# Bigger chunks and loads, with the sign masks written over the input ring through a second SBUF tensor; load, count and buffer planning rewritten to match

A Trainium2 kernel in raw Bass, reviewed for correctness before it was run.

## The reference

~~~python
import numpy as np
import jax
import jax.numpy as jnp
def _softmax(x, axis=-1):
    return jax.nn.softmax(x, axis=axis)
def _gelu(x):
    return jax.nn.gelu(x, approximate=True)
def _silu(x):
    return jax.nn.silu(x)
def _sigmoid(x):
    return jax.nn.sigmoid(x)
def _layernorm(x, axis=-1, eps=1e-05):
    m = jnp.mean(x, axis=axis, keepdims=True)
    v = jnp.var(x, axis=axis, keepdims=True)
    return (x - m) / jnp.sqrt(v + eps)
def _scatter_add(tgt, idx, src, axis=0):
    return tgt.at[idx].add(src)
def _segment_sum(src, seg, n):
    return jax.ops.segment_sum(src, seg, n)
kernel_name = 'mk_rec_standalone_d1_rec_r8_ec5f32'
def setup_inputs(seed: int=0):
    np.random.seed(seed)
    _w = jnp.asarray
    def _rec_inputs():
        import jax
        import jax.numpy as jnp
        _rk = jax.random.key(seed)
        r_x0 = jax.random.bernoulli(jax.random.fold_in(_rk, 1), 1e-05, (1024, 12500)).astype(jnp.float32)
        r_x1 = jax.random.bernoulli(jax.random.fold_in(_rk, 2), 2e-05, (1024, 6250)).astype(jnp.float32)
        r_x2 = jax.random.bernoulli(jax.random.fold_in(_rk, 3), 5e-05, (1024, 2500)).astype(jnp.float32)
        r_x3 = jax.random.bernoulli(jax.random.fold_in(_rk, 4), 0.0001, (1024, 1250)).astype(jnp.float32)
        r_x4 = jax.random.bernoulli(jax.random.fold_in(_rk, 5), 0.0002, (1024, 625)).astype(jnp.float32)
        r_x5 = jax.random.bernoulli(jax.random.fold_in(_rk, 6), 0.0005, (1024, 250)).astype(jnp.float32)
        r_x6 = jax.random.bernoulli(jax.random.fold_in(_rk, 7), 0.001, (1024, 1000)).astype(jnp.float32)
        r_x7 = jax.random.bernoulli(jax.random.fold_in(_rk, 8), 0.002, (1024, 500)).astype(jnp.float32)
        r_x8 = jax.random.bernoulli(jax.random.fold_in(_rk, 9), 0.005, (1024, 200)).astype(jnp.float32)
        r_x9 = jax.random.bernoulli(jax.random.fold_in(_rk, 10), 0.01, (1024, 100)).astype(jnp.float32)
        return (r_x0, r_x1, r_x2, r_x3, r_x4, r_x5, r_x6, r_x7, r_x8, r_x9)
    r_x0, r_x1, r_x2, r_x3, r_x4, r_x5, r_x6, r_x7, r_x8, r_x9 = _rec_inputs()
    def _L0_rec_setup():
        import jax, jax.numpy as jnp
        import numpy as np
        VOCABS = [12500, 6250, 2500, 1250, 625, 250, 1000, 500, 200, 100]
        BATCH = 1024
        EMB_DIM = 64
        key = jax.random.key(seed)
        inp = {}
        for i, v in enumerate(VOCABS):
            key, k_idx, k_w = jax.random.split(key, 3)
            idx = jax.random.randint(k_idx, (BATCH,), 0, v)
            inp[f'x{i}'] = jax.nn.one_hot(idx, v, dtype=jnp.float32)
            inp[f'w{i}'] = jax.random.normal(k_w, (v, EMB_DIM), dtype=jnp.float32) * 0.05
        return inp
    _L0_rec_all = _L0_rec_setup()
    _L0_rec_in = {k: v for k, v in _L0_rec_all.items() if k in ('w0', 'w1', 'w2', 'w3', 'w4', 'w5', 'w6', 'w7', 'w8', 'w9')}
    del _L0_rec_all
    return {'r_x0': r_x0, 'r_x1': r_x1, 'r_x2': r_x2, 'r_x3': r_x3, 'r_x4': r_x4, 'r_x5': r_x5, 'r_x6': r_x6, 'r_x7': r_x7, 'r_x8': r_x8, 'r_x9': r_x9, 'L0_rec_w0': _L0_rec_in['w0'], 'L0_rec_w1': _L0_rec_in['w1'], 'L0_rec_w2': _L0_rec_in['w2'], 'L0_rec_w3': _L0_rec_in['w3'], 'L0_rec_w4': _L0_rec_in['w4'], 'L0_rec_w5': _L0_rec_in['w5'], 'L0_rec_w6': _L0_rec_in['w6'], 'L0_rec_w7': _L0_rec_in['w7'], 'L0_rec_w8': _L0_rec_in['w8'], 'L0_rec_w9': _L0_rec_in['w9']}
def reference(r_x0, r_x1, r_x2, r_x3, r_x4, r_x5, r_x6, r_x7, r_x8, r_x9, L0_rec_w0, L0_rec_w1, L0_rec_w2, L0_rec_w3, L0_rec_w4, L0_rec_w5, L0_rec_w6, L0_rec_w7, L0_rec_w8, L0_rec_w9):
    import jax
    import jax.numpy as jnp
    def _L0_rec_ref(x0, x1, x2, x3, x4, x5, x6, x7, x8, x9, w0, w1, w2, w3, w4, w5, w6, w7, w8, w9):
        import jax, jax.numpy as jnp
        import numpy as np
        VOCABS = [12500, 6250, 2500, 1250, 625, 250, 1000, 500, 200, 100]
        BATCH = 1024
        EMB_DIM = 64
        xs = [x0, x1, x2, x3, x4, x5, x6, x7, x8, x9]
        ws = [w0, w1, w2, w3, w4, w5, w6, w7, w8, w9]
        embs = [jnp.dot(x, w) for x, w in zip(xs, ws)]
        emb_sum = embs[0]
        q_emb = jnp.dot(xs[0] ** 2, ws[0] ** 2)
        for i in range(1, len(xs)):
            emb_sum = emb_sum + embs[i]
            q_emb = q_emb + jnp.dot(xs[i] ** 2, ws[i] ** 2)
        fm_ans = 0.5 * (emb_sum ** 2 - q_emb)
        return jnp.concatenate([fm_ans] + embs, axis=-1)
    y = _L0_rec_ref(r_x0, r_x1, r_x2, r_x3, r_x4, r_x5, r_x6, r_x7, r_x8, r_x9, L0_rec_w0, L0_rec_w1, L0_rec_w2, L0_rec_w3, L0_rec_w4, L0_rec_w5, L0_rec_w6, L0_rec_w7, L0_rec_w8, L0_rec_w9)
    return y
_drawn_inputs = setup_inputs
def setup_inputs(seed=0):
    import zlib
    import numpy as np
    out = dict(_drawn_inputs(seed))
    spreads = {}
    factors = {}
    for name, (base, spread) in spreads.items():
        noise = np.random.default_rng([zlib.crc32(name.encode()), seed]).standard_normal(out[name].shape)
        drawn = base * np.exp(spread * noise) if base else spread * noise
        out[name] = jnp.asarray(drawn.astype(out[name].dtype))
    for name, factor in factors.items():
        out[name] = (out[name] * factor).astype(out[name].dtype)
    return out
~~~

## The kernel before

This version passed the check below.

~~~python
from contextlib import ExitStack
import concourse.bass as bass
from concourse import mybir
ALU = mybir.AluOpType
ACT = mybir.ActivationFunctionType
F32 = mybir.dt.float32
F32R = mybir.dt.float32r
U32 = mybir.dt.uint32
U8 = mybir.dt.uint8
BF16 = mybir.dt.bfloat16
I32 = mybir.dt.int32
P = 128
D = 64
BATCH = 1024
NB = BATCH // P
HALF = BATCH // 2
VOCABS = [12500, 6250, 2500, 1250, 625, 250, 1000, 500, 200, 100]
NT = len(VOCABS)
TILES = [-(-v // P) for v in VOCABS]
TAIL = [-(-(v - P * (tiles - 1)) // 16) * 16 if tiles > 1 else P for v, tiles in zip(VOCABS, TILES)]
H = "halves"
FULL = [2, 2, 2, 2]
ORDER = [
    (8, [[1, 1]]),
    (9, [[1]]),
    (5, [[1, 1]]),
    (4, [[2, 2, 1]]),
    (7, [[2, 1, 1]]),
    (3, [[2, 2, 2], [2, 1, 1]]),
    (1, [FULL] * 6 + [[1]]),
    (6, [[2, 2, 2, 1, 1]]),
    (0, [FULL] * 12 + [[1, 1]]),
    (2, [FULL, [2, 1, 1, 1, 1], [1, 1, 1, 1, H]]),
]
LAST = ORDER[-1][0]
CHUNK = max(FULL)
GROUP = sum(FULL)
LOAD = 4
RING = 20
LANDS = 16
SETS = 5
WHOLES = 3
PAIRS = 4
AHEAD = 3
COPY_AFTER, TURN_AFTER, TAKE_AFTER = 1, 2, 4
PROBE = 1.0 + 2.0 ** -20
class Chunk:
    def __init__(self, k, table, tile, n, at, half=None):
        self.k, self.table, self.tile, self.n, self.at = k, table, tile, n, at
        self.halves = (0, 1) if half is None else (half,)
        self.first, self.width = (half or 0) * HALF, len(self.halves) * HALF
        self.tail = tile + n == TILES[table]
        self.group = self.count = None
class Load:
    def __init__(self, i, table, tile, n, first, width, at):
        self.i, self.table, self.tile, self.n, self.at = i, table, tile, n, at
        self.first, self.width, self.length = first, width, n * width
        self.tail = tile + n == TILES[table]
        self.land, self.turn = i % LANDS, i // LANDS
class Count:
    def __init__(self, c, loads, chunks):
        self.c, self.loads, self.chunks = c, loads, chunks
        self.at, self.length = loads[0].at, sum(load.length for load in loads)
        for chunk in chunks:
            chunk.count = self
class Group:
    def __init__(self, g, place, table, tile, sizes, k):
        self.g, self.place, self.table, self.tile = g, place, table, tile
        self.whole, self.pair = g % WHOLES, g % PAIRS
        self.chunks, at = [], 0
        for n in sizes:
            if n == H:
                n = 2
                for half in range(2):
                    self.chunks.append(Chunk(k + len(self.chunks), table, tile + at, 1, at, half))
            else:
                self.chunks.append(Chunk(k + len(self.chunks), table, tile + at, n, at))
            at += n
        for chunk in self.chunks:
            chunk.group = self
        self.tiles, self.end = at, k + len(self.chunks)
        self.before = P - TAIL[table] if tile + at == TILES[table] > 1 else 0
        self.loads = 1 + (self.tiles > 1) + 1 if self.before else 1
def plan():
    groups, k = [], 0
    for n, (table, lists) in enumerate(ORDER):
        tile = 0
        for sizes in lists:
            groups.append(Group(len(groups), n, table, tile, sizes, k))
            k, tile = groups[-1].end, tile + groups[-1].tiles
        assert tile == TILES[table] and lists[-1][-1] == (H if table == LAST else 1)
    return groups
GROUPS = plan()
CHUNKS = [chunk for group in GROUPS for chunk in group.chunks]
NGROUPS, NCHUNKS = len(GROUPS), len(CHUNKS)
def plan_counts():
    lists = []
    for group in GROUPS:
        joined = []
        for chunk in group.chunks:
            most = 2 if group.table == LAST else LOAD
            if joined and (chunk.tail or sum(c.n for c in joined) + chunk.n > most or
                           len(chunk.halves) < len(joined[0].halves)):
                lists.append(joined)
                joined = []
            joined.append(chunk)
        lists.append(joined)
    loads, counts, at = [], [], 0
    for chunks in lists:
        one = chunks[0]
        if len(one.halves) == 1:
            parts = [(one.tile, 1), (one.tile + 1, 1)]
        elif one.table == LAST:
            parts = [(chunk.tile, chunk.n) for chunk in chunks]
        else:
            parts = [(one.tile, sum(chunk.n for chunk in chunks))]
        length = sum(n for _, n in parts) * BATCH
        at = 0 if at + length > RING * BATCH else at
        own = []
        for first in range(0, BATCH, one.width):
            for i, (tile, n) in enumerate(parts):
                here = at + first + sum(m for _, m in parts[:i]) * BATCH
                own.append(Load(len(loads) + len(own), one.table, tile, n, first, one.width, here))
        at += length
        counts.append(Count(len(counts), own, chunks))
        place = own[0].at
        for chunk in chunks:
            chunk.place, place = place, place + chunk.n * chunk.width
            chunk.load = max((load for load in own if load.at < place), key=lambda load: load.at)
        for load in own:
            load.count = counts[-1]
        loads += own
    counts[-1].loads.sort(key=lambda load: load.at)
    for load in loads:
        had = [other.count for other in loads[:load.i] if other.land == load.land or
               other.at < load.at + load.length and load.at < other.at + other.length]
        load.free = max([count.c + 1 for count in had] + [0])
    return loads, counts
LOADS, COUNTS = plan_counts()
FINAL = COUNTS.pop()
NCOUNTS = len(COUNTS)
BEGIN = [min(g.chunks[0].k for g in GROUPS if g.place == n) for n in range(NT)]
END = [max(g.end for g in GROUPS if g.place == n) for n in range(NT)]
W_LOADS = [sum(other.loads for other in GROUPS[:group.g + 1] if other.whole == group.whole)
           for group in GROUPS]
FLAG_MAX = P * sum(TILES) * BATCH
def due(k, after):
    return [n for n in range(NT - 1) if min(END[n] - 1 + after, NCHUNKS - 1) == k]
def rec_kernel(nc, xs, ws, out):
    x_dram = [x[0:P * (n - 1)].rearrange("(p t) b -> p (t b)", p=P) if n > 1 else None
              for n, x in zip(TILES, xs)]
    x_end = [x[max(P * (n - 2) + rows, 0):P * (n - 1) + rows] for n, rows, x in zip(TILES, TAIL, xs)]
    w_dram = [w.rearrange("(p t) d -> p (t d)", p=P) for w in ws]
    with ExitStack() as ctx:
        def sb(name, shape, dt):
            return ctx.enter_context(nc.sbuf_tensor(name, shape, dt))
        def sem(name):
            return ctx.enter_context(nc.semaphore(name))
        sums = ctx.enter_context(nc.psum_tensor("sums", [P, NB, 512], F32))
        x_ring = sb("x_ring", [P, RING * BATCH], F32)
        is_set = [sb(f"is_set{i}", [P, CHUNK * BATCH], F32R) for i in range(SETS)]
        is_one = [sb(f"is_one{i}", [P, LOAD * BATCH], U8) for i in range(2)]
        one_counts = sb("one_counts", [P, NCOUNTS], F32)
        set_counts = sb("set_counts", [P, NCHUNKS + 1], F32)
        one_sum = sb("one_sum", [P, 1], F32)
        set_sum = sb("set_sum", [P, 1], F32)
        odd_sum = sb("odd_sum", [P, 1], F32)
        inexact = sb("inexact", [P, 1], F32)
        minus_ones = sb("minus_ones", [P, 1], BF16)
        flag_sum = sb("flag_sum", [1, 1], F32)
        odd_flag = sb("odd_flag", [1, 1], I32)
        ones = sb("ones", [P, 1], F32)
        identity = sb("identity", [P, P], F32)
        probe = sb("probe", [P, 1], F32)
        probe_high = sb("probe_high", [P, 1], F32R)
        whole = [sb(f"whole{i}", [P, 2, GROUP, D], F32) for i in range(WHOLES)]
        high = [sb(f"high{i}", [P, GROUP, 2 * D], F32R) for i in range(PAIRS)]
        low = [sb(f"low{i}", [P, GROUP, 2 * D], F32R) for i in range(PAIRS)]
        turned = [sb(f"turned{i}", [P, BATCH], F32) for i in range(2)]
        total = sb("total", [P, BATCH], F32)
        weight = sb("weight", [P, 1], F32)
        results = sb("results", [P, NT + 1, NB, D], F32)
        w_landed = [sem(f"w_landed{i}") for i in range(WHOLES)]
        x_landed = [sem(f"x_landed{s}") for s in range(LANDS)]
        x_multiplied = sem("x_multiplied")
        ones_counted = sem("ones_counted")
        set_counted = sem("set_counted")
        squared = sem("squared")
        high_ready = sem("high_ready")
        probe_ready = sem("probe_ready")
        parts_ready = sem("parts_ready")
        constants = sem("constants")
        unit_ready = sem("unit_ready")
        sums_copied = sem("sums_copied")
        sums_turned = sem("sums_turned")
        emb_copied = sem("emb_copied")
        added = sem("added")
        total_turned = sem("total_turned")
        total_weighted = sem("total_weighted")
        squared_sum = sem("squared_sum")
        fm_ready = sem("fm_ready")
        sums_counted = sem("sums_counted")
        pieces_ready = sem("pieces_ready")
        half_multiplied = sem("half_multiplied")
        masked = sem("masked")
        flag_added = sem("flag_added")
        odd_summed = sem("odd_summed")
        flag_ready = sem("flag_ready")
        stored = sem("stored")
        gx_landed = sem("gx_landed")
        gw_landed = sem("gw_landed")
        gz_landed = sem("gz_landed")
        gx_ready = sem("gx_ready")
        g_multiplied = sem("g_multiplied")
        g_added = sem("g_added")
        g_chain = sem("g_chain")
        g_done = sem("g_done")
        block = ctx.enter_context(nc.Block())
        def in_ring(at, length):
            return x_ring[:, at:at + length]
        def upper(words):
            return words.bitcast(BF16).rearrange("p (e h) -> p e h", h=2)[:, :, 1]
        def part_of(group, part):
            return part[group.pair][:, 0:group.tiles, :].rearrange("p t (m d) -> p m t d", m=2)
        def summing(n, half):
            return 2 * (n % 2) + half
        def turning(n):
            return sums[:, 4 + n % 2, :].rearrange("p (b d) -> p b d", d=D)
        turned_total = sums[:, 6:8, :].rearrange("p a (b m d) -> p (a b) m d", m=2, d=D)
        last_ones = is_one[NCOUNTS % 2][:, :].bitcast(BF16)
        flag_terms = turned[(NT - 1) % 2][0:1, 0:HALF]
        pieces = results[:, 0, :, :].rearrange("p b d -> p (b d)")[:, 0:6 * D].rearrange(
            "p (i e) -> p i e", i=3)
        halves = (slice(0, NB // 2), slice(NB // 2, NB))
        half_squared = turned[NT % 2][:, 0:NB * D].rearrange("p (b d) -> p b d", d=D)
        g_total = in_ring(2 * BATCH, 2 * NB * D).rearrange("p (b m d) -> p b m d", m=2, d=D)
        g_weights = in_ring(4 * BATCH, 2 * D).rearrange("p (m d) -> p m d", m=2)
        @block.sync
        def _(sp):
            free = 0
            for load in LOADS:
                if load.free > free:
                    free = load.free
                    sp.wait_ge(ones_counted, free)
                    sp.wait_ge(set_counted, COUNTS[free - 1].chunks[-1].k + 1)
                at = load.tile * BATCH + load.first
                sp.dma_start(in_ring(load.at, load.length),
                             x_end[load.table][:, load.first:load.first + load.width] if load.tail else
                             x_dram[load.table][:, at:at + load.length]
                             ).then_inc(x_landed[load.land], 16)
            for n, (t, _) in enumerate(ORDER[:-1]):
                sp.wait_ge(emb_copied, n + 1)
                sp.dma_start(out[t + 1], results[:, t + 1, :, :]).then_inc(stored, 16)
            for half, blocks in enumerate(halves):
                sp.wait_ge(fm_ready, half + 1)
                sp.dma_start(out[0][:, blocks, :], results[:, 0, blocks, :]).then_inc(stored, 16)
            sp.wait_ge(flag_ready, 1)
            odd = sp.value_load(odd_flag[0:1, 0:1], min_val=0, max_val=FLAG_MAX)
            sp.wait_ge(stored, 16 * (NT + 2))
            with sp.If(odd != 0):
                base = zeros = 0
                for t in range(NT):
                    end, rows = TILES[t] - 1, TAIL[t]
                    if end:
                        with sp.Fori(0, end) as i:
                            sp.wait_ge(g_multiplied, base + i + 1)
                            sp.dma_start(in_ring(0, BATCH), x_dram[t][:, bass.ds(i * BATCH, BATCH)]
                                         ).then_inc(gx_landed, 16)
                            sp.dma_start(g_weights[:, 0, :], w_dram[t][:, bass.ds(i * D, D)]
                                         ).then_inc(gw_landed, 16)
                    sp.wait_ge(g_multiplied, base + end + 1)
                    sp.dma_start(in_ring(0, BATCH), x_end[t]).then_inc(gx_landed, 16)
                    w_end, before = w_dram[t][:, end * D:TILES[t] * D], P - rows if end else 0
                    if before:
                        sp.dma_start(g_weights[0:before, 0, :], w_end[rows:P]).then_inc(gz_landed, 16)
                        zeros += 1
                        sp.wait_ge(gz_landed, 16 * zeros)
                    sp.dma_start(g_weights[before:P, 0, :], w_end[0:P - before]).then_inc(gw_landed, 16)
                    base += TILES[t]
                sp.wait_ge(g_done, 1)
                for n in range(NT + 1):
                    sp.dma_start(out[n], results[:, n, :, :]).then_inc(stored, 16)
                sp.wait_ge(stored, 16 * (NT + 2) + 16 * (NT + 1))
        @block.scalar
        def _(act):
            def load_w(group):
                if group.g >= WHOLES:
                    act.wait_ge(parts_ready, group.g - WHOLES + 1)
                at, w, landed = group.tile * D, w_dram[group.table], w_landed[group.whole]
                straight = group.tiles - 1 if group.before else group.tiles
                if straight:
                    act.dma_start(whole[group.whole][:, 0, 0:straight, :], w[:, at:at + straight * D]
                                  ).then_inc(landed, 16)
                if group.before:
                    before, rows = group.before, P - group.before
                    end = whole[group.whole][:, 0, straight, :]
                    w_end = w[:, at + straight * D:at + group.tiles * D]
                    act.dma_start(end[before:P], w_end[0:rows]).then_inc(landed, 16)
                    act.dma_start(end[0:before], w_end[rows:P]).then_inc(landed, 16)
            def square(group):
                act.wait_ge(w_landed[group.whole], 16 * W_LOADS[group.g])
                w = whole[group.whole][:, :, 0:group.tiles, :]
                nc.scalar.activation(w[:, 1], w[:, 0], ACT.Square).then_inc(squared, 1)
            def count_set(chunk):
                act.wait_ge(x_landed[chunk.load.land], 16 * (chunk.load.turn + 1))
                if chunk.k >= SETS:
                    act.wait_ge(x_multiplied, chunk.k - SETS + 1)
                length = chunk.n * chunk.width
                nc.scalar.activation(
                    is_set[chunk.k % SETS][:, 0:length], in_ring(chunk.place, length).bitcast(U32),
                    ACT.Sign, accum_out=set_counts[:, chunk.k:chunk.k + 1]).then_inc(set_counted, 1)
            def copy_sums(n):
                act.wait_ge(x_multiplied, END[n])
                if n >= 2:
                    act.wait_ge(sums_turned, n - 1)
                    act.wait_ge(added, n - 1)
                at = summing(n, 0)
                nc.scalar.activation(turned[n % 2][:, :].rearrange("p (a b) -> p a b", a=2),
                                     sums[:, at:at + 2, :], ACT.Copy).then_inc(sums_copied, 1)
            def copy_emb(n, t):
                act.wait_ge(sums_turned, n + 1)
                nc.scalar.activation(results[:, t + 1, :, :], turning(n), ACT.Copy
                                     ).then_inc(emb_copied, 1)
            for group in GROUPS[:AHEAD]:
                load_w(group)
            act.wait_ge(constants, 8)
            for group in GROUPS[:AHEAD - 1]:
                square(group)
            for group in GROUPS:
                for c, chunk in enumerate(group.chunks):
                    count_set(chunk)
                    if c == min(1, len(group.chunks) - 1):
                        if group.g + AHEAD < NGROUPS:
                            load_w(GROUPS[group.g + AHEAD])
                    if c == min(2, len(group.chunks) - 1) and group.g + AHEAD - 1 < NGROUPS:
                        square(GROUPS[group.g + AHEAD - 1])
                    for n in due(chunk.k, COPY_AFTER):
                        copy_sums(n)
                    for n in due(chunk.k, TAKE_AFTER):
                        copy_emb(n, ORDER[n][0])
            for load in FINAL.loads[2:]:
                act.wait_ge(x_landed[load.land], 16 * (load.turn + 1))
            act.wait_ge(x_multiplied, NCHUNKS - SETS + 1)
            nc.scalar.activation(is_set[NCHUNKS % SETS][:, 0:BATCH],
                                 in_ring(FINAL.at + BATCH, BATCH).bitcast(U32), ACT.Sign,
                                 accum_out=set_counts[:, NCHUNKS:]).then_inc(set_counted, 1)
            n = NT - 1
            act.wait_ge(sums_turned, n)
            for half, blocks in enumerate(halves):
                act.wait_ge(added, n + half + 1)
                nc.scalar.activation(turned[n % 2][:, half * HALF:(half + 1) * HALF],
                                     sums[:, summing(n, half), :], ACT.Copy).then_inc(sums_copied, 1)
                act.wait_ge(total_turned, half + 1)
                nc.scalar.activation(half_squared[:, blocks, :], turned_total[:, blocks, 0, :], ACT.Square,
                                     scale=0.5).then_inc(squared_sum, 1)
            act.wait_ge(sums_turned, NT)
            nc.scalar.activation(results[:, LAST + 1, :, :], turning(n), ACT.Copy).then_inc(emb_copied, 1)
            act.wait_ge(emb_copied, NT)
            act.dma_start(out[LAST + 1], results[:, LAST + 1, :, :]).then_inc(stored, 16)
            act.wait_ge(odd_summed, 1)
            nc.scalar.activation(flag_terms, sums[0:1, summing(NT - 2, 0), :], ACT.Copy,
                                 accum_out=flag_sum[:, :]).then_inc(flag_added, 1)
            act.wait_ge(flag_added, 1)
            nc.scalar.activation(odd_flag[:, :], flag_sum[:, :], ACT.Copy).then_inc(flag_ready, 1)
        @block.gpsimd
        def _(pool):
            pool.wait_ge(constants, 8)
            nc.gpsimd.affine_select(identity[:, :], identity[:, :], [[-1, P]], ALU.is_equal, 0.0, base=0,
                                    channel_multiplier=1).then_inc(unit_ready, 1)
            nc.gpsimd.tensor_copy(probe_high[:, :], probe[:, :]).then_inc(probe_ready, 1)
            def weigh():
                pool.wait_ge(added, NT - 1)
                nc.gpsimd.tensor_scalar(total[:, :], total[:, :], weight[:, 0:1], None, ALU.mult
                                        ).then_inc(total_weighted, 1)
            adds_after = {}
            for n in range(NT - 1):
                ready = min(END[n] - 1 + COPY_AFTER, NCHUNKS - 1)
                at = min(CHUNKS[ready].group.g + AHEAD - 1, NGROUPS - 1)
                adds_after[at] = adds_after.get(at, []) + [n]
            for group in GROUPS:
                g = group.g
                w, first = whole[group.whole][:, :, 0:group.tiles, :], part_of(group, high)
                pool.wait_ge(squared, g + 1)
                if g >= PAIRS:
                    pool.wait_ge(x_multiplied, GROUPS[g - PAIRS].end)
                if g == NGROUPS - 1:
                    nc.gpsimd.tensor_copy(pieces[:, 0, :].rearrange("p (m d) -> p m d", m=2),
                                          whole[group.whole][:, :, group.tiles - 1, :]
                                          ).then_inc(pieces_ready, 1)
                nc.gpsimd.tensor_copy(first, w).then_inc(high_ready, 1)
                pool.wait_ge(high_ready, g + 1)
                nc.gpsimd.tensor_tensor(part_of(group, low), w, first.bitcast(F32),
                                        ALU.subtract).then_inc(parts_ready, 1)
                if g == NGROUPS - 1:
                    for i in range(2):
                        pool.wait_ge(pieces_ready, i + 1)
                        nc.gpsimd.tensor_tensor(pieces[:, i + 1, :], pieces[:, i, :], upper(pieces[:, i, :]),
                                                ALU.subtract).then_inc(pieces_ready, 1)
                for n in adds_after.get(g, []):
                    pool.wait_ge(sums_copied, n + 1)
                    if n:
                        pool.wait_ge(added, n)
                        nc.gpsimd.tensor_tensor(total[:, :], total[:, :], turned[n % 2][:, :], ALU.add
                                                ).then_inc(added, 1)
                    else:
                        nc.gpsimd.tensor_copy(total[:, :], turned[n % 2][:, :]).then_inc(added, 1)
            weigh()
            for half in range(2):
                for load in FINAL.loads[2 * half:2 * half + 2]:
                    pool.wait_ge(x_landed[load.land], 16 * (load.turn + 1))
                pool.wait_ge(ones_counted, NCOUNTS - 1)
                nc.gpsimd.tensor_scalar(last_ones[:, half * BATCH:(half + 1) * BATCH],
                                        in_ring(FINAL.at + half * BATCH, BATCH), 1.0, None, ALU.is_equal
                                        ).then_inc(masked, 1)
        @block.tensor
        def _(pe):
            def multiply(chunk):
                group, n = chunk.group, chunk.group.place
                pe.wait_ge(set_counted, chunk.k + 1)
                if chunk.k == BEGIN[n] and n >= 2:
                    pe.wait_ge(sums_copied, n - 1)
                x = is_set[chunk.k % SETS]
                for t in range(chunk.n):
                    for part in (low, high):
                        w = part[group.pair][:, chunk.at + t, :]
                        first = chunk.k == BEGIN[n] and t == 0 and part is low
                        for half in chunk.halves:
                            at = t * chunk.width + half * HALF - chunk.first
                            last = nc.tensor.matmul(sums[:, summing(n, half), :], w,
                                                    x[:, at:at + HALF], start=first, stop=False,
                                                    skip_group_check=True)
                last.then_inc(x_multiplied, 1)
            def multiply_last(half):
                load = FINAL.loads[2 + half]
                pe.wait_ge(x_landed[load.land], 16 * (load.turn + 1))
                pe.wait_ge(pieces_ready, 3)
                for i in range(3):
                    last = nc.tensor.matmul(sums[:, summing(NT - 1, half), :], upper(pieces[:, i, :]),
                                            upper(in_ring(load.at, HALF)), start=False, stop=False,
                                            skip_group_check=True)
                return last
            def turn(n, blocks):
                for b in range(blocks.start, blocks.stop):
                    last = nc.tensor.transpose(turning(n)[:, b, :], turned[n % 2][0:D, b * P:(b + 1) * P],
                                               identity[0:D, 0:D])
                return last
            pe.wait_ge(constants, 8)
            pe.wait_ge(unit_ready, 1)
            for group in GROUPS:
                pe.wait_ge(parts_ready, group.g + 1)
                for chunk in group.chunks:
                    if chunk.k == NCHUNKS - 1:
                        multiply_last(0).then_inc(half_multiplied, 1)
                        multiply_last(1)
                    multiply(chunk)
                    for n in due(chunk.k, TURN_AFTER):
                        pe.wait_ge(sums_copied, n + 1)
                        if n >= 2:
                            pe.wait_ge(emb_copied, n - 1)
                        turn(n, slice(0, NB)).then_inc(sums_turned, 1)
            n = NT - 1
            for half, blocks in enumerate(halves):
                pe.wait_ge(added, n + half + 1)
                for b in range(blocks.start, blocks.stop):
                    last = nc.tensor.transpose(turned_total[:, b, :, :], total[:, b * P:(b + 1) * P],
                                               identity[:, :])
                last.then_inc(total_turned, 1)
            pe.wait_ge(emb_copied, n - 1)
            for half, blocks in enumerate(halves):
                pe.wait_ge(sums_copied, n + half + 1)
                last = turn(n, blocks)
            last.then_inc(sums_turned, 1)
            flag = sums[0:1, summing(NT - 2, 0), :]
            for i in range(4):
                pe.wait_ge(masked, i // 2 + 1)
                nc.tensor.matmul(flag, minus_ones[:, :], last_ones[:, i * HALF:(i + 1) * HALF], start=i == 0,
                                 stop=False, skip_group_check=True)
            pe.wait_ge(sums_counted, 4)
            nc.tensor.matmul(flag[:, 0:1], inexact[:, :], ones[:, 0:1], start=False, stop=False,
                             skip_group_check=True)
            nc.tensor.matmul(flag[:, 0:1], odd_sum[:, :], ones[:, 0:1], start=False, stop=True,
                             skip_group_check=True).then_inc(odd_summed, 1)
            pe.wait_ge(flag_ready, 1)
            odd = pe.value_load(odd_flag[0:1, 0:1], min_val=0, max_val=FLAG_MAX)
            with pe.If(odd != 0):
                with pe.Fori(0, sum(TILES)) as i:
                    pe.wait_ge(gx_landed, 16 * (i + 1))
                    pe.wait_ge(gw_landed, 16 * (i + 1))
                    pe.wait_ge(gx_ready, 2 * (i + 1))
                    for b in range(NB):
                        block_b = slice(b * P, (b + 1) * P)
                        nc.tensor.matmul(sums[:, b, 0:D], in_ring(0, BATCH)[:, block_b],
                                         g_weights[:, 0, :], start=True, stop=True,
                                         skip_group_check=True)
                        last = nc.tensor.matmul(sums[:, b, D:2 * D], in_ring(BATCH, BATCH)[:, block_b],
                                                g_weights[:, 1, :], start=False, stop=True,
                                                skip_group_check=True)
                    last.then_inc(g_multiplied, 1)
        @block.vector
        def _(dve):
            nc.vector.memset(ones[:, :], 1.0).then_inc(constants, 1)
            nc.vector.memset(identity[:, :], 1.0).then_inc(constants, 1)
            nc.vector.memset(minus_ones[:, :], -1.0).then_inc(constants, 1)
            nc.vector.memset(probe[:, :], PROBE).then_inc(constants, 1)
            nc.vector.memset(weight[0:D, :], 1.0).then_inc(constants, 1)
            nc.vector.memset(weight[D:, :], 0.5).then_inc(constants, 1)
            nc.vector.memset(one_counts[:, :], 0.0).then_inc(constants, 1)
            nc.vector.memset(set_counts[:, :], 0.0).then_inc(constants, 1)
            dve.wait_ge(constants, 8)
            def count_ones(at, length, c):
                if c >= 2:
                    dve.wait_ge(ones_counted, c - 1)
                nc.vector.tensor_scalar(
                    is_one[c % 2][:, 0:length], in_ring(at, length), 1.0, None, ALU.is_equal, ALU.add,
                    accum_out=one_counts[:, c:c + 1]).then_inc(ones_counted, 1)
            dve.wait_ge(probe_ready, 1)
            nc.vector.tensor_scalar(inexact[:, :], probe_high[:, :].bitcast(F32), 1.0, None, ALU.not_equal
                                    ).then_inc(sums_counted, 1)
            for count in COUNTS:
                for load in count.loads:
                    dve.wait_ge(x_landed[load.land], 16 * (load.turn + 1))
                count_ones(count.at, count.length, count.c)
            n = NT - 1
            dve.wait_ge(total_weighted, 1)
            for half in range(2):
                if half == 0:
                    dve.wait_ge(half_multiplied, 1)
                else:
                    dve.wait_ge(x_multiplied, NCHUNKS)
                at = slice(half * HALF, (half + 1) * HALF)
                nc.vector.scalar_tensor_tensor(out=total[:, at], in0=sums[:, summing(n, half), :],
                                               scalar=weight[:, 0:1], in1=total[:, at], op0=ALU.mult,
                                               op1=ALU.add).then_inc(added, 1)
                if half == 0:
                    dve.wait_ge(ones_counted, NCOUNTS)
                    nc.vector.tensor_reduce(one_sum[:, :], one_counts[:, :], mybir.AxisListType.X, ALU.add
                                            ).then_inc(sums_counted, 1)
            dve.wait_ge(set_counted, NCHUNKS + 1)
            nc.vector.tensor_reduce(set_sum[:, :], set_counts[:, :], mybir.AxisListType.X, ALU.add
                                    ).then_inc(sums_counted, 1)
            dve.wait_ge(sums_counted, 3)
            nc.vector.tensor_tensor(odd_sum[:, :], set_sum[:, :], one_sum[:, :], ALU.subtract
                                    ).then_inc(sums_counted, 1)
            for half, blocks in enumerate(halves):
                dve.wait_ge(squared_sum, half + 1)
                nc.vector.scalar_tensor_tensor(out=results[:, 0, blocks, :], in0=half_squared[:, blocks, :],
                                               scalar=2.0, in1=turned_total[:, blocks, 1, :],
                                               op0=ALU.mult, op1=ALU.subtract).then_inc(fm_ready, 1)
            dve.wait_ge(flag_ready, 1)
            odd = dve.value_load(odd_flag[0:1, 0:1], min_val=0, max_val=FLAG_MAX)
            with dve.If(odd != 0):
                steps = [0]
                def g_link(ins):
                    ins.then_inc(g_chain, 1)
                    steps[0] += 1
                    dve.wait_ge(g_chain, steps[0])
                emb_sum, q_total, fm = g_total[:, :, 0, :], g_total[:, :, 1, :], results[:, 0, :, :]
                dve.wait_ge(stored, 16 * (NT + 2))
                nc.vector.nop().then_inc(g_multiplied, 1)
                g_link(nc.vector.memset(g_total[:, :, :, :], 0.0))
                base = 0
                for t in range(NT):
                    emb = results[:, t + 1, :, :]
                    g_link(nc.vector.memset(emb, 0.0))
                    def add_tile(i):
                        dve.wait_ge(gx_landed, 16 * (base + i + 1))
                        dve.wait_ge(gw_landed, 16 * (base + i + 1))
                        x, w = in_ring(0, BATCH), g_weights[:, 0, :]
                        nc.vector.tensor_tensor(in_ring(BATCH, BATCH), x, x, ALU.mult
                                                ).then_inc(gx_ready, 1)
                        nc.vector.tensor_tensor(g_weights[:, 1, :], w, w, ALU.mult).then_inc(gx_ready, 1)
                        dve.wait_ge(g_multiplied, base + i + 2)
                        nc.vector.tensor_tensor(emb, emb, sums[:, :, 0:D], ALU.add)
                        nc.vector.tensor_tensor(q_total, q_total, sums[:, :, D:2 * D], ALU.add
                                                ).then_inc(g_added, 1)
                        dve.wait_ge(g_added, base + i + 1)
                    if TILES[t] > 1:
                        with dve.Fori(0, TILES[t] - 1) as i:
                            add_tile(i)
                    add_tile(TILES[t] - 1)
                    base += TILES[t]
                    g_link(nc.vector.tensor_tensor(emb_sum, emb_sum, emb, ALU.add))
                g_link(nc.vector.tensor_tensor(fm, emb_sum, emb_sum, ALU.mult))
                g_link(nc.vector.tensor_tensor(fm, fm, q_total, ALU.subtract))
                nc.vector.tensor_scalar(fm, fm, 0.5, None, ALU.mult).then_inc(g_done, 1)
def kernel(**inputs):
    import numpy as _np
    import concourse.bacc as _bacc
    from concourse.bass_utils import run_bass_kernel_spmd as _run
    nc = _bacc.Bacc("TRN2", target_bir_lowering=False, num_devices=1)
    arrays, xs, ws = {}, [], []
    for i, (tiles, rows) in enumerate(zip(TILES, TAIL)):
        x, w = _np.asarray(inputs[f"r_x{i}"]), _np.asarray(inputs[f"L0_rec_w{i}"])
        full = P * (tiles - 1)
        x = _np.pad(x.T, ((0, full + rows - VOCABS[i]), (0, 0)))
        w = _np.pad(w, ((0, full + P - VOCABS[i]), (0, 0)))
        w = _np.concatenate([w[:full].reshape(P, tiles - 1, D), w[full:].reshape(P, 1, D)], 1)
        for name, a, aps in ((f"in_x{i}_dram", x, xs), (f"in_w{i}_dram", w.reshape(P * tiles, D), ws)):
            a = _np.ascontiguousarray(a)
            arrays[name] = a
            aps.append(nc.dram_tensor(name, a.shape, F32, kind="ExternalInput").ap())
    out = nc.dram_tensor("out_0_dram", (NT + 1, P, NB, D), F32, kind="ExternalOutput").ap()
    rec_kernel(nc, xs, ws, out)
    r = _run(nc, [arrays], core_ids=[0])
    got = r.results[0]["out_0_dram"]
    return _np.ascontiguousarray(got.transpose(2, 1, 0, 3).reshape(BATCH, (NT + 1) * D))
~~~

## The change

The change reduces the number of mask and wait steps by using chunks of up to four tiles and loads of up to eight. It drops the five separate mask buffers: `is_set` becomes an F32R tensor over the same bytes as `x_ring`, so ScalarE turns each landed chunk into its mask in place once VectorE has counted it. The space saved extends the ring from 20 to 32 tiles. The small last chunks write their masks to a free part of the ring, so ScalarE need not wait for VectorE near the end.

~~~diff
--- before.py
+++ after.py
@@ -18,50 +18,52 @@
 NT = len(VOCABS)
 TILES = [-(-v // P) for v in VOCABS]
 TAIL = [-(-(v - P * (tiles - 1)) // 16) * 16 if tiles > 1 else P for v, tiles in zip(VOCABS, TILES)]
 H = "halves"
-FULL = [2, 2, 2, 2]
+FULL = [4, 4]
 ORDER = [
     (8, [[1, 1]]),
     (9, [[1]]),
     (5, [[1, 1]]),
-    (4, [[2, 2, 1]]),
-    (7, [[2, 1, 1]]),
-    (3, [[2, 2, 2], [2, 1, 1]]),
+    (4, [[4, 1]]),
+    (7, [[3, 1]]),
+    (3, [FULL, [1, 1]]),
     (1, [FULL] * 6 + [[1]]),
-    (6, [[2, 2, 2, 1, 1]]),
+    (6, [[4, 3, 1]]),
     (0, [FULL] * 12 + [[1, 1]]),
     (2, [FULL, [2, 1, 1, 1, 1], [1, 1, 1, 1, H]]),
 ]
 LAST = ORDER[-1][0]
 CHUNK = max(FULL)
 GROUP = sum(FULL)
-LOAD = 4
-RING = 20
+LOAD = 8
+RING = 32
 LANDS = 16
-SETS = 5
 WHOLES = 3
-PAIRS = 4
+PAIRS = 3
 AHEAD = 3
-COPY_AFTER, TURN_AFTER, TAKE_AFTER = 1, 2, 4
+COPY_AFTER, TURN_AFTER, TAKE_AFTER = 1, 2, 3
 PROBE = 1.0 + 2.0 ** -20
 class Chunk:
     def __init__(self, k, table, tile, n, at, half=None):
         self.k, self.table, self.tile, self.n, self.at = k, table, tile, n, at
         self.halves = (0, 1) if half is None else (half,)
         self.first, self.width = (half or 0) * HALF, len(self.halves) * HALF
+        self.length = n * self.width
         self.tail = tile + n == TILES[table]
-        self.group = self.count = None
+        self.group = self.count = self.place = self.dest = self.load = None
+        self.dest_free = 0
 class Load:
     def __init__(self, i, table, tile, n, first, width, at):
         self.i, self.table, self.tile, self.n, self.at = i, table, tile, n, at
         self.first, self.width, self.length = first, width, n * width
         self.tail = tile + n == TILES[table]
         self.land, self.turn = i % LANDS, i // LANDS
+        self.chunks, self.free = [], 0
 class Count:
     def __init__(self, c, loads, chunks):
         self.c, self.loads, self.chunks = c, loads, chunks
-        self.at, self.length = loads[0].at, sum(load.length for load in loads)
+        self.at, self.length = chunks[0].place, sum(chunk.length for chunk in chunks)
         for chunk in chunks:
             chunk.count = self
 class Group:
     def __init__(self, g, place, table, tile, sizes, k):
@@ -92,53 +94,73 @@
     return groups
 GROUPS = plan()
 CHUNKS = [chunk for group in GROUPS for chunk in group.chunks]
 NGROUPS, NCHUNKS = len(GROUPS), len(CHUNKS)
-def plan_counts():
-    lists = []
+LATE = [chunk for group in GROUPS if group.table == LAST for chunk in group.chunks if chunk.n < CHUNK]
+LATE_AT = (GROUP + sum(chunk.length for chunk in LATE) // BATCH + 1) * BATCH
+def plan_loads():
+    loads, counts, at, owner = [], [], 0, [0] * (2 * RING)
+    def place(table, tile, n, chunks, first=0, width=BATCH):
+        load = Load(len(loads), table, tile, n, first, width, at)
+        load.chunks = chunks
+        loads.append(load)
+        return load
     for group in GROUPS:
-        joined = []
-        for chunk in group.chunks:
-            most = 2 if group.table == LAST else LOAD
-            if joined and (chunk.tail or sum(c.n for c in joined) + chunk.n > most or
-                           len(chunk.halves) < len(joined[0].halves)):
-                lists.append(joined)
-                joined = []
-            joined.append(chunk)
-        lists.append(joined)
-    loads, counts, at = [], [], 0
-    for chunks in lists:
-        one = chunks[0]
-        if len(one.halves) == 1:
-            parts = [(one.tile, 1), (one.tile + 1, 1)]
-        elif one.table == LAST:
-            parts = [(chunk.tile, chunk.n) for chunk in chunks]
-        else:
-            parts = [(one.tile, sum(chunk.n for chunk in chunks))]
-        length = sum(n for _, n in parts) * BATCH
-        at = 0 if at + length > RING * BATCH else at
-        own = []
-        for first in range(0, BATCH, one.width):
-            for i, (tile, n) in enumerate(parts):
-                here = at + first + sum(m for _, m in parts[:i]) * BATCH
-                own.append(Load(len(loads) + len(own), one.table, tile, n, first, one.width, here))
-        at += length
-        counts.append(Count(len(counts), own, chunks))
-        place = own[0].at
-        for chunk in chunks:
-            chunk.place, place = place, place + chunk.n * chunk.width
-            chunk.load = max((load for load in own if load.at < place), key=lambda load: load.at)
-        for load in own:
-            load.count = counts[-1]
-        loads += own
-    counts[-1].loads.sort(key=lambda load: load.at)
+        last, chunks = group.table == LAST, group.chunks
+        if last and group.tile == 0:
+            at = 0
+        while chunks:
+            one = chunks[0]
+            if len(one.halves) == 1:
+                own = []
+                for half, chunk in enumerate(chunks):
+                    chunk.place = at + half * HALF
+                    for i in range(2):
+                        load = place(one.table, one.tile + i, 1, chunks, half * HALF, HALF)
+                        load.at = at + i * BATCH + half * HALF
+                        own.append(load)
+                    chunk.load = own[-2]
+                final = Count(len(counts), sorted(own, key=lambda load: load.at), chunks)
+                final.at, final.length = at, 2 * BATCH
+                at, chunks = at + 2 * BATCH, []
+                continue
+            joined = [one]
+            if not one.tail and one not in LATE:
+                for chunk in chunks[1:]:
+                    if chunk.tail or sum(c.n for c in joined) + chunk.n > LOAD:
+                        break
+                    joined.append(chunk)
+            chunks = chunks[len(joined):]
+            n = sum(chunk.n for chunk in joined)
+            at = 0 if at + n * BATCH > RING * BATCH else at
+            load = place(one.table, one.tile, n, joined)
+            for chunk in joined:
+                chunk.place, chunk.load, at = at, load, at + chunk.length
+    k = 0
+    while CHUNKS[k].width == BATCH:
+        both = [CHUNKS[k]]
+        if CHUNKS[k] in LATE and CHUNKS[k].n == 1 and CHUNKS[k + 1].width == BATCH:
+            both.append(CHUNKS[k + 1])
+        counts.append(Count(len(counts), [chunk.load for chunk in both], both))
+        k += len(both)
+    final.c = len(counts)
+    for chunk in CHUNKS:
+        chunk.dest = chunk.place
+    dest = LATE_AT
+    for chunk in LATE:
+        chunk.dest, dest = dest, dest + chunk.length
+    assert dest + BATCH <= RING * BATCH and LATE_AT >= at
     for load in loads:
-        had = [other.count for other in loads[:load.i] if other.land == load.land or
+        had = [other for other in loads[:load.i] if other.land == load.land or
                other.at < load.at + load.length and load.at < other.at + other.length]
-        load.free = max([count.c + 1 for count in had] + [0])
-    return loads, counts
-LOADS, COUNTS = plan_counts()
-FINAL = COUNTS.pop()
+        load.free = max([chunk.k + 1 for other in had for chunk in other.chunks if other.chunks != load.chunks] + [0])
+    for chunk in LATE:
+        had = [other for other in loads if other.chunks[-1].k < LATE[0].k and
+               other.at < LATE_AT + GROUP * BATCH * 4 and LATE_AT < other.at + other.length]
+        chunk.dest_free = max(c.k + 1 for other in had for c in other.chunks)
+    return loads, counts, final
+LOADS, COUNTS, FINAL = plan_loads()
+SPARE_AT = LATE[-1].dest + LATE[-1].length
 NCOUNTS = len(COUNTS)
 BEGIN = [min(g.chunks[0].k for g in GROUPS if g.place == n) for n in range(NT)]
 END = [max(g.end for g in GROUPS if g.place == n) for n in range(NT)]
 W_LOADS = [sum(other.loads for other in GROUPS[:group.g + 1] if other.whole == group.whole)
@@ -156,11 +178,12 @@
             return ctx.enter_context(nc.sbuf_tensor(name, shape, dt))
         def sem(name):
             return ctx.enter_context(nc.semaphore(name))
         sums = ctx.enter_context(nc.psum_tensor("sums", [P, NB, 512], F32))
+        with nc.sbuf_tensor("is_set", [P, RING * BATCH], F32R) as is_set:
+            pass
         x_ring = sb("x_ring", [P, RING * BATCH], F32)
-        is_set = [sb(f"is_set{i}", [P, CHUNK * BATCH], F32R) for i in range(SETS)]
-        is_one = [sb(f"is_one{i}", [P, LOAD * BATCH], U8) for i in range(2)]
+        is_one = [sb(f"is_one{i}", [P, CHUNK * BATCH], U8) for i in range(2)]
         one_counts = sb("one_counts", [P, NCOUNTS], F32)
         set_counts = sb("set_counts", [P, NCHUNKS + 1], F32)
         one_sum = sb("one_sum", [P, 1], F32)
         set_sum = sb("set_sum", [P, 1], F32)
@@ -240,10 +263,9 @@
             free = 0
             for load in LOADS:
                 if load.free > free:
                     free = load.free
-                    sp.wait_ge(ones_counted, free)
-                    sp.wait_ge(set_counted, COUNTS[free - 1].chunks[-1].k + 1)
+                    sp.wait_ge(x_multiplied, free)
                 at = load.tile * BATCH + load.first
                 sp.dma_start(in_ring(load.at, load.length),
                              x_end[load.table][:, load.first:load.first + load.width] if load.tail else
                              x_dram[load.table][:, at:at + load.length]
@@ -301,14 +323,16 @@
                 act.wait_ge(w_landed[group.whole], 16 * W_LOADS[group.g])
                 w = whole[group.whole][:, :, 0:group.tiles, :]
                 nc.scalar.activation(w[:, 1], w[:, 0], ACT.Square).then_inc(squared, 1)
             def count_set(chunk):
-                act.wait_ge(x_landed[chunk.load.land], 16 * (chunk.load.turn + 1))
-                if chunk.k >= SETS:
-                    act.wait_ge(x_multiplied, chunk.k - SETS + 1)
-                length = chunk.n * chunk.width
+                if chunk.dest == chunk.place:
+                    act.wait_ge(ones_counted, chunk.count.c + 1)
+                else:
+                    act.wait_ge(x_landed[chunk.load.land], 16 * (chunk.load.turn + 1))
+                    act.wait_ge(x_multiplied, chunk.dest_free)
                 nc.scalar.activation(
-                    is_set[chunk.k % SETS][:, 0:length], in_ring(chunk.place, length).bitcast(U32),
+                    is_set[:, chunk.dest:chunk.dest + chunk.length],
+                    in_ring(chunk.place, chunk.length).bitcast(U32),
                     ACT.Sign, accum_out=set_counts[:, chunk.k:chunk.k + 1]).then_inc(set_counted, 1)
             def copy_sums(n):
                 act.wait_ge(x_multiplied, END[n])
                 if n >= 2:
@@ -328,21 +352,20 @@
                 square(group)
             for group in GROUPS:
                 for c, chunk in enumerate(group.chunks):
                     count_set(chunk)
-                    if c == min(1, len(group.chunks) - 1):
+                    if c == 0:
                         if group.g + AHEAD < NGROUPS:
                             load_w(GROUPS[group.g + AHEAD])
-                    if c == min(2, len(group.chunks) - 1) and group.g + AHEAD - 1 < NGROUPS:
+                    if c == min(1, len(group.chunks) - 1) and group.g + AHEAD - 1 < NGROUPS:
                         square(GROUPS[group.g + AHEAD - 1])
                     for n in due(chunk.k, COPY_AFTER):
                         copy_sums(n)
                     for n in due(chunk.k, TAKE_AFTER):
                         copy_emb(n, ORDER[n][0])
             for load in FINAL.loads[2:]:
                 act.wait_ge(x_landed[load.land], 16 * (load.turn + 1))
-            act.wait_ge(x_multiplied, NCHUNKS - SETS + 1)
-            nc.scalar.activation(is_set[NCHUNKS % SETS][:, 0:BATCH],
+            nc.scalar.activation(is_set[:, SPARE_AT:SPARE_AT + BATCH],
                                  in_ring(FINAL.at + BATCH, BATCH).bitcast(U32), ACT.Sign,
                                  accum_out=set_counts[:, NCHUNKS:]).then_inc(set_counted, 1)
             n = NT - 1
             act.wait_ge(sums_turned, n)
@@ -418,17 +441,16 @@
                 group, n = chunk.group, chunk.group.place
                 pe.wait_ge(set_counted, chunk.k + 1)
                 if chunk.k == BEGIN[n] and n >= 2:
                     pe.wait_ge(sums_copied, n - 1)
-                x = is_set[chunk.k % SETS]
                 for t in range(chunk.n):
                     for part in (low, high):
                         w = part[group.pair][:, chunk.at + t, :]
                         first = chunk.k == BEGIN[n] and t == 0 and part is low
                         for half in chunk.halves:
-                            at = t * chunk.width + half * HALF - chunk.first
+                            at = chunk.dest + t * chunk.width + half * HALF - chunk.first
                             last = nc.tensor.matmul(sums[:, summing(n, half), :], w,
-                                                    x[:, at:at + HALF], start=first, stop=False,
+                                                    is_set[:, at:at + HALF], start=first, stop=False,
                                                     skip_group_check=True)
                 last.then_inc(x_multiplied, 1)
             def multiply_last(half):
                 load = FINAL.loads[2 + half]
~~~

## The check

The check is the build for the chip, then a run in the instruction-level simulator with its race detector on. The run must end, and the outputs must be finite and agree with the reference within bounds. The ways it can end:

A. it passes
B. a data race: two accesses to the same memory (SBUF, PSUM or DRAM) that nothing orders, a PSUM bank conflict among them
C. a semaphore race: a wait that different increments can meet, or an increment or clear that is not ordered with a wait and can change what the wait sees
D. deadlock or hang: instructions wait on each other for ever, whether the build finds the cycle, the simulator stops, or the run times out
E. NaN or inf turns up in an output or on the way
F. wrong values: finite, but they differ from the reference by more than the check allows
G. a read of memory that was never written or still holds another tile's data, or an access out of bounds
H. the build refuses the kernel: no space, an operand or instruction that the hardware rules do not allow, or a check of the builder such as low-precision accumulation
I. the chip stops the program with an error

## The review, before the run

**Plan.** There are 31 groups, 68 chunks, 49 loads and 62 counts. Every list in `ORDER` covers its table (2, 1, 2, 5, 4, 10, 49, 8, 98 and 20 tiles). Multi-tile loads stop before the tail, so `x_dram` is never over-read: table 6 loads tiles 0–6 of 7. No reference to `SETS` remains.

**Ring, chunks 0–56 (in place).** The order on one byte range is as follows:
- DMA writes, and DVE waits on `x_landed` and counts.
- ACT waits `ones_counted, chunk.count.c + 1` (here c equals k) and overwrites.
- PE waits `set_counted, chunk.k + 1` and reads.
- SP waits `x_multiplied, free` before reloading.

The single SP wait covers DVE and ACT transitively. Sample values: load 13 (tiles 0–8) waits for 6, load 14 for 11, load 16 for 15, load 35 for 49. Each covers every chunk of the overlapped loads.

**Late chunks 57–67.** Their inputs lie in tiles 8–20 and their masks in 20–31; the spare is 31–32. `LATE_AT` is 20 and `at` ends at 20, so both asserts hold exactly. `dest_free` is 55: the last loads touching tiles 20–32 are 32, 33 and 34 (chunks 51–54), and no later load goes above tile 20. DVE, Pool and `multiply_last` therefore read untouched x. Removing the wait before the spare write is safe, because ACT has already passed 55.

**Landing semaphores.** Load i reuses the land of load i−16 only after all of that load's chunks are multiplied, so DVE's wait has already passed. Loads 36–48 use 13 distinct lands and have no successor. No wait can be met by the wrong turn.

**Counts.** Counts 0–57 hold one chunk each. Four pairs (58/59, 60/61, 62/63, 64/65) are contiguous in the ring. `is_one` is 4096 bytes wide, and the largest count is 4096. `last_ones` is `is_one[0]`, last written by count 60, and Pool waits for 61. `set_counted` reaches 69, as DVE expects. Set and one counts cover the same tiles, so the fallback flag stays zero for 0/1 input.

**Weights.** With `PAIRS = 3`, Pool waits `GROUPS[g - PAIRS].end`, which matches `g % PAIRS`. `load_w` waits for the previous user of `whole` through `parts_ready`.

**Deadlock.** `load_w(g+3)` now sits at chunk 0 of group g and needs Pool's group g. That needs `squared` g+1 (done two groups earlier) and PE through group g−3, whose masks ACT has already issued. Tightest place: at chunk 9, `copy_sums(4)` needs `added` 3, which Pool gives after group 5; Pool needs `x_multiplied` 5 there. `TAKE_AFTER = 3` puts `copy_emb(n)` at END+2, one chunk after PE's turn at END+1, with the needed mask already issued. No cycle found.

**PSUM.** Banks, `start` flags and turn buffers keep their guards. The half chunks index `dest + half*HALF - first`, which is `dest`, as it should be.

**Space.** The Trainium skill's SBUF page gives about 208 KiB usable per partition on trn2. The new ring takes 131072 bytes. The old ring plus mask buffers plus the fourth high/low pair took 81920 + 40960 + 8192, the same sum. The count tensors shrink, so the total is no larger than in the version that passed.

**Numerics.** Masks are exact 0/1 and the weight split is unchanged. An ACT write onto its own input at equal width and equal addresses is elementwise.

**Least trust.** `with nc.sbuf_tensor("is_set", ...) as is_set: pass` uses a handle after its scope ends. It relies on `x_ring` getting the same address and on the builder accepting the handle. It also relies on any float32r producer check going by tensor, since DMA writes F32 into the same bytes. Both tensors have equal size and `is_set` is the first SBUF allocation, so reuse of the address is natural. Every read goes through the tensor that last wrote the bytes. No shown code closes the builder's side.

Chances: A 0.75, B 0.07, C 0.01, D 0.03, E 0.01, F 0.02, G 0.03, H 0.07, I 0.01.

Forecast: A.

## The result

The version passed the check.

## An earlier try

An earlier version of this change failed with a data race:

~~~text
RaceCondition: Single-core race (core 0)
READ(x_ring) without proper synchronization with prior op WRITE(x_ring) that updates x_landed15 to 48, but this READ only waited on x_landed15 >= 32. The prior op is SDMA packets on HWDGE queue of SP (qSPDynamicHW) engines 0,1,2,3,4,5,6,7,8,9,10,11,12,13,14,15 (#47 on engine 0).
Prior Instruction I-121 :  SP DMACopy out=[dt.float32@x_ring_set+18944:[[32768, 128], [1, 512]]] in=[dt.float32@in_x2_dram_set+18944:[[19456, 128], [1, 512]]] queue=qSPDynamicHW mode=Copy oob_is_err=True cce_op=AluOpType.bypass single_packet=False ant_dge_precooked=True  update:S[x_landed15]+=16
Current Instruction I-919 :  PL TensorScalarPtr wait:S[ones_counted]>=61 out=[dt.bfloat16@is_one0_set:[[2048, 128], [1, 1024]]] in=[dt.float32@x_ring_set+18432:[[32768, 128], [1, 1024]], 1] op0=AluOpType.is_equal reverse0=False op1=AluOpType.bypass reverse1=False apply_transpose=False is_tensor_scalar_addr=False is_scalar_tensor_tensor=False is_tensor_tensor_scan=False negate_second_output=False  update:S[masked]++1
~~~

From that version to this one:

~~~diff
--- before.py
+++ after.py
@@ -119,7 +119,7 @@
                         load.at = at + i * BATCH + half * HALF
                         own.append(load)
                     chunk.load = own[-2]
-                final = Count(len(counts), own, chunks)
+                final = Count(len(counts), sorted(own, key=lambda load: load.at), chunks)
                 final.at, final.length = at, 2 * BATCH
                 at, chunks = at + 2 * BATCH, []
                 continue
~~~

## Why

**Reads of the last two tiles.** This is the one place where a run shows the break. `FINAL` is made of four half-tile loads, numbers 45 to 48. They are created half by half, so their ring starts in creation order are 18432, 19456, 18944 and 19968. Three readers pick loads from this list by index:
- Pool waits on `FINAL.loads[2 * half:2 * half + 2]` and then reads `in_ring(FINAL.at + half * BATCH, BATCH)`.
- ScalarE waits on `FINAL.loads[2:]` and reads from `FINAL.at + BATCH`.
- PE in `multiply_last` takes `FINAL.loads[2 + half]`, both for the wait and for the address.

All three pick loads as if the list were sorted by address. In the earlier try it held creation order, so Pool's first pair was loads 45 and 46. Its read of 18432 to 19456 also needs load 47, which starts at 18944 and raises `x_landed15` to 48. The tool message names those numbers: the read covers `x_ring_set+18432`, and it had waited only for `x_landed15 >= 32`, the previous turn. The Trainium skill's DMA page ("DMA: Bandwidth & Descriptors") states that only the full increment means the data has landed, so waits on loads 45 and 46 say nothing of load 47.

`Count(len(counts), sorted(own, key=lambda load: load.at), chunks)` is the whole difference to the version that passed. The kernel before had the same order from `counts[-1].loads.sort(...)`, which the planner of the earlier try did not carry over. By the code, unsorted PE would also have multiplied the last tile's weights with bytes at 18944, which belong to the tile before. The first report hid that, so it is not run.

`chunk.load = own[-2]` is set in the loop, before the sort, so each half chunk keeps the load of its own half.

**Masks written over the ring.** For chunks 0 to 56, `dest` equals `place`. ScalarE waits `ones_counted, chunk.count.c + 1` before it overwrites x. PE waits `set_counted, chunk.k + 1`, and SP reloads after `x_multiplied, free`. A wait on `x_landed` alone would let ScalarE overwrite x before VectorE has counted it (not run).

**Late chunks 57 to 67.** Their x lies in ring tiles 8 to 20 and their masks in 20 to 31. The spare mask takes tile 31. The last earlier loads in tiles 20 and above are numbers 32 to 34, with chunks up to 54, so `dest_free` is 55. Before chunk 57, ScalarE has already waited for `x_multiplied` 55 in `copy_sums(8)`, which follows chunk 55, so by the code this wait repeats one that already holds.

**Counts.** There are 68 chunks and 62 counts. The printed wait `ones_counted>=61` in the earlier try agrees with `NCOUNTS - 1`.

**The alias.** `is_set` is the first SBUF allocation, is released at once, and has the size of `x_ring`, which is allocated next. The pass shows that the builder accepts the handle after its scope and that the values come out right.

**Not settled.** Whether the race detector compares the two handles by address is not shown. If it goes by tensor, the in-place order rests on the waits above. The reference inputs are all 0 or 1, so the counts should agree. The flag also adds `inexact`, which is zero if the F32R copy of `PROBE` rounds to 1.0. In that case the branch under `odd != 0` is not taken, and the pass says little about it.

## On a chip

ScalarE reads x and writes its mask over the same bytes in one instruction; that this is safe elementwise on the chip rests on nothing shown, since the skill's VectorE page speaks of overlap only for VectorE and finds trouble there with partial overlap. Whether the fallback branch under `odd != 0` ran is not shown; by the code it does not for these inputs if the F32R copy of `PROBE` rounds to 1.0, and then it stays untested.

## The review in hindsight

The forecast was right, and the chain it set out for in-place chunks (`ones_counted`, `set_counted`, `x_multiplied`) and its figures for late chunks (`dest_free` 55, masks in tiles 20 to 31) hold.

There is a real gap. "DVE, Pool and `multiply_last` therefore read untouched x" proves only that no mask overwrites the last tiles. It does not ask whether the waits before those reads cover the loads that bring the bytes. The list `FINAL.loads` is sliced or indexed by position in three engines, and the rewritten planner creates it in another order than the slices need. Only the `sorted(own, key=lambda load: load.at)` call closes this, and the review never mentions it. The earlier try failed exactly there. Listing the four starts, 18432, 19456, 18944 and 19968, against Pool's slice would have closed the place by code.

The least trust went to the handle used after its scope. That was a fair doubt, and the builder accepted it.

## What to carry to other kernels

When a planner is rewritten, find every consumer that indexes or slices its lists, and check the order each one relies on; one sort that is left out lets a wait name the wrong load. For each read of a range filled by several DMAs, list the loads by start address and check that each one's semaphore and turn is waited for. Proving that nothing overwrites a buffer is a separate question from proving that it has been filled.
